# First-panel row sums moved from the scalar engine to the vector engine, with the h0 pipeline and the adjacency loads rescheduled

A Trainium2 kernel in raw Bass, reviewed for correctness before it was run.

## The reference

~~~python
import numpy as np
import jax
import jax.numpy as jnp
def _softmax(x, axis=-1):
    return jax.nn.softmax(x, axis=axis)
def _gelu(x):
    return jax.nn.gelu(x, approximate=True)
def _silu(x):
    return jax.nn.silu(x)
def _sigmoid(x):
    return jax.nn.sigmoid(x)
def _layernorm(x, axis=-1, eps=1e-05):
    m = jnp.mean(x, axis=axis, keepdims=True)
    v = jnp.var(x, axis=axis, keepdims=True)
    return (x - m) / jnp.sqrt(v + eps)
def _scatter_add(tgt, idx, src, axis=0):
    return tgt.at[idx].add(src)
def _segment_sum(src, seg, n):
    return jax.ops.segment_sum(src, seg, n)
kernel_name = 'mk_adj_preln_d4_adj_r2_9affea'
def setup_inputs(seed: int=0):
    np.random.seed(seed)
    _w = jnp.asarray
    def _rec_inputs():
        import jax
        import jax.numpy as jnp
        _gk = jax.random.key(seed)
        x = 0.0001732 + 1 * jax.random.normal(jax.random.fold_in(_gk, 1), (5120, 64), jnp.float32)
        _a = jax.random.bernoulli(jax.random.fold_in(_gk, 2), 0.00078125, (5120, 5120))
        _a = jnp.logical_or(_a, jnp.swapaxes(_a, -1, -2))
        _a = jnp.logical_or(_a, jnp.eye(5120, dtype=bool))
        _af = _a.astype(jnp.float32)
        _af = _af * jax.random.uniform(jax.random.fold_in(_gk, 3), (5120, 5120), jnp.float32, 0.05, 0.02)
        adj = _af
        return (x, adj)
    x, adj = _rec_inputs()
    def _L0_gnn_setup():
        import jax, jax.numpy as jnp
        import numpy as np
        N_USERS = 2048
        N_ITEMS = 3072
        EMB = 64
        LN_EPS = 1e-05
        key = jax.random.key(seed)
        ks = jax.random.split(key, 10)
        N = N_USERS + N_ITEMS
        ego = jax.random.normal(ks[0], (N, EMB), jnp.float32)
        adj = (jax.random.uniform(ks[1], (N, N), jnp.float32) < 0.01).astype(jnp.float32) * 0.02
        xav = float(np.sqrt(6.0 / (EMB + EMB)))
        W_u = jax.random.uniform(ks[2], (EMB, EMB), jnp.float32, -xav, xav)
        W_i = jax.random.uniform(ks[3], (EMB, EMB), jnp.float32, -xav, xav)
        diag_u = jax.random.uniform(ks[4], (N_USERS,), jnp.float32, 0.99, 1.01)
        diag_i = jax.random.uniform(ks[5], (N_ITEMS,), jnp.float32, 0.99, 1.01)
        par_u = jax.random.uniform(ks[6], (2,), jnp.float32, 0.0, 0.99)
        par_i = jax.random.uniform(ks[7], (2,), jnp.float32, 0.0, 0.99)
        ln_gamma = jnp.ones((EMB,), jnp.float32)
        ln_beta = jnp.zeros((EMB,), jnp.float32)
        return {'ego_embeddings': ego, 'adj': adj, 'W_u': W_u, 'diag_u': diag_u, 'par_u': par_u, 'W_i': W_i, 'diag_i': diag_i, 'par_i': par_i, 'ln_gamma': ln_gamma, 'ln_beta': ln_beta}
    _L0_gnn_all = _L0_gnn_setup()
    _L0_gnn_in = {k: v for k, v in _L0_gnn_all.items() if k in ('W_u', 'diag_u', 'par_u', 'W_i', 'diag_i', 'par_i', 'ln_gamma', 'ln_beta')}
    del _L0_gnn_all
    def _L1_gnn_setup():
        import jax, jax.numpy as jnp
        import numpy as np
        N = 5000
        DIM = 64
        F_CONST = 1.0
        B_CONST = 0.1
        R_CONST = 0.01
        key = jax.random.key(seed)
        k1, k2 = jax.random.split(key)
        t = jnp.zeros((1,), dtype=jnp.float32)
        x = jax.random.uniform(k1, (N, DIM), dtype=jnp.float32)
        A = jax.random.uniform(k2, (N, N), dtype=jnp.float32)
        return {'t': t, 'x': x, 'A': A}
    _L1_gnn_all = _L1_gnn_setup()
    _L1_gnn_in = {k: v for k, v in _L1_gnn_all.items() if k in ('t',)}
    del _L1_gnn_all
    def _L2_gnn_setup():
        import jax, jax.numpy as jnp
        import numpy as np
        N, IN_F, OUT_F, K = (8192, 64, 64, 4)
        key = jax.random.key(seed)
        k1, k2, k3 = jax.random.split(key, 3)
        x = jax.random.normal(k1, (N, IN_F), dtype=jnp.float32)
        L_scaled = jax.random.normal(k2, (N, N), dtype=jnp.float32) / np.sqrt(N)
        fan_in, fan_out = (K * IN_F, OUT_F)
        bound = np.sqrt(6.0 / (fan_in + fan_out))
        weight = jax.random.uniform(k3, (K, IN_F, OUT_F), dtype=jnp.float32, minval=-bound, maxval=bound)
        bias = jnp.zeros((OUT_F,), dtype=jnp.float32)
        return {'x': x, 'L_scaled': L_scaled, 'weight': weight, 'bias': bias}
    _L2_gnn_all = _L2_gnn_setup()
    _L2_gnn_in = {k: v for k, v in _L2_gnn_all.items() if k in ('weight', 'bias')}
    del _L2_gnn_all
    def _L3_gnn_setup():
        import jax, jax.numpy as jnp
        import numpy as np
        N, D_IN, D_OUT = (8192, 64, 64)
        AVG_DEG = 32.0
        L2_EPS = 1e-12
        key = jax.random.key(seed)
        kx, ka, kw, kb = jax.random.split(key, 4)
        X = jax.random.normal(kx, (N, D_IN), dtype=jnp.float32)
        adj = (jax.random.uniform(ka, (N, N)) < AVG_DEG / N).astype(jnp.float32)
        bound = 1.0 / np.sqrt(2 * D_IN)
        W = jax.random.uniform(kw, (2 * D_IN, D_OUT), dtype=jnp.float32, minval=-bound, maxval=bound)
        b = jax.random.uniform(kb, (D_OUT,), dtype=jnp.float32, minval=-bound, maxval=bound)
        return {'X': X, 'adj': adj, 'W': W, 'b': b}
    _L3_gnn_all = _L3_gnn_setup()
    _L3_gnn_in = {k: v for k, v in _L3_gnn_all.items() if k in ('W', 'b')}
    del _L3_gnn_all
    return {'x': x, 'adj': adj, 'L0_gnn_W_u': _L0_gnn_in['W_u'], 'L0_gnn_diag_u': _L0_gnn_in['diag_u'], 'L0_gnn_par_u': _L0_gnn_in['par_u'], 'L0_gnn_W_i': _L0_gnn_in['W_i'], 'L0_gnn_diag_i': _L0_gnn_in['diag_i'], 'L0_gnn_par_i': _L0_gnn_in['par_i'], 'L0_gnn_ln_gamma': _L0_gnn_in['ln_gamma'], 'L0_gnn_ln_beta': _L0_gnn_in['ln_beta'], 'L1_gnn_t': _L1_gnn_in['t'], 'L2_gnn_weight': _L2_gnn_in['weight'], 'L2_gnn_bias': _L2_gnn_in['bias'], 'L3_gnn_W': _L3_gnn_in['W'], 'L3_gnn_b': _L3_gnn_in['b']}
def reference(x, adj, L0_gnn_W_u, L0_gnn_diag_u, L0_gnn_par_u, L0_gnn_W_i, L0_gnn_diag_i, L0_gnn_par_i, L0_gnn_ln_gamma, L0_gnn_ln_beta, L1_gnn_t, L2_gnn_weight, L2_gnn_bias, L3_gnn_W, L3_gnn_b):
    import jax
    import jax.numpy as jnp
    def _L0_gnn_ref(ego_embeddings, adj, W_u, diag_u, par_u, W_i, diag_i, par_i, ln_gamma, ln_beta):
        import jax, jax.numpy as jnp
        import numpy as np
        N_USERS = 2048
        N_ITEMS = 3072
        EMB = 64
        LN_EPS = 1e-05
        nu = diag_u.shape[0]
        res = ego_embeddings
        ego_u = ego_embeddings[:nu]
        ego_i = ego_embeddings[nu:]
        u = par_u[0] * par_u[1] * (diag_u[:, None] * ego_u @ W_u) + ego_u
        i = par_i[0] * par_i[1] * (diag_i[:, None] * ego_i @ W_i) + ego_i
        e = jnp.concatenate([u, i], axis=0)
        h = adj @ (adj.T @ e)
        mu = jnp.mean(h, axis=-1, keepdims=True)
        var = jnp.var(h, axis=-1, keepdims=True)
        out = (h - mu) * jax.lax.rsqrt(var + LN_EPS) * ln_gamma + ln_beta + res
        return out
    def _L1_gnn_ref(t, x, A):
        import jax, jax.numpy as jnp
        import numpy as np
        N = 5000
        DIM = 64
        F_CONST = 1.0
        B_CONST = 0.1
        R_CONST = 0.01
        Ax = A @ x
        outer = R_CONST * jnp.sum(x * Ax, axis=1, keepdims=True)
        return F_CONST - B_CONST * x - outer
    def _L2_gnn_ref(x, L_scaled, weight, bias):
        import jax, jax.numpy as jnp
        import numpy as np
        N, IN_F, OUT_F, K = (8192, 64, 64, 4)
        Tx_prev2 = x
        Tx_prev1 = L_scaled @ x
        out = Tx_prev2 @ weight[0]
        if K > 1:
            out = out + Tx_prev1 @ weight[1]
        for k in range(2, K):
            Tx_curr = 2.0 * (L_scaled @ Tx_prev1) - Tx_prev2
            out = out + Tx_curr @ weight[k]
            Tx_prev2, Tx_prev1 = (Tx_prev1, Tx_curr)
        return out + bias
    def _L3_gnn_ref(X, adj, W, b):
        import jax, jax.numpy as jnp
        import numpy as np
        N, D_IN, D_OUT = (8192, 64, 64)
        AVG_DEG = 32.0
        L2_EPS = 1e-12
        deg = jnp.clip(jnp.sum(adj, axis=1, keepdims=True) + 1.0, 1.0, None)
        h_neigh = (adj @ X + X) / deg
        concat = jnp.concatenate([X, h_neigh], axis=1)
        z = concat @ W + b
        out = jax.nn.relu(z)
        norm = jnp.linalg.norm(out, axis=1, keepdims=True)
        return out / jnp.maximum(norm, L2_EPS)
    h = jnp.maximum(_layernorm(x, axis=-1), 0.0)
    x = x + _L0_gnn_ref(h, adj, L0_gnn_W_u, L0_gnn_diag_u, L0_gnn_par_u, L0_gnn_W_i, L0_gnn_diag_i, L0_gnn_par_i, L0_gnn_ln_gamma, L0_gnn_ln_beta)
    h = jnp.maximum(_layernorm(x, axis=-1), 0.0)
    x = x + _L1_gnn_ref(L1_gnn_t, h, adj)
    h = jnp.maximum(_layernorm(x, axis=-1), 0.0)
    x = x + _L2_gnn_ref(h, adj, L2_gnn_weight, L2_gnn_bias)
    h = jnp.maximum(_layernorm(x, axis=-1), 0.0)
    x = x + _L3_gnn_ref(h, adj, L3_gnn_W, L3_gnn_b)
    return x
_drawn_inputs = setup_inputs
def setup_inputs(seed=0):
    import zlib
    import numpy as np
    out = dict(_drawn_inputs(seed))
    spreads = {'L0_gnn_ln_gamma': (1.0, 0.2), 'L0_gnn_ln_beta': (0.0, 0.1), 'L2_gnn_bias': (0.0, 0.1)}
    factors = {'L0_gnn_diag_u': 8.0, 'L0_gnn_diag_i': 8.0, 'L3_gnn_b': 8.0}
    for name, (base, spread) in spreads.items():
        noise = np.random.default_rng([zlib.crc32(name.encode()), seed]).standard_normal(out[name].shape)
        drawn = base * np.exp(spread * noise) if base else spread * noise
        out[name] = jnp.asarray(drawn.astype(out[name].dtype))
    for name, factor in factors.items():
        out[name] = (out[name] * factor).astype(out[name].dtype)
    return out
~~~

## The kernel before

This version passed the check below.

Parts that the change does not touch are left out, as marked.

~~~python
from contextlib import ExitStack
import concourse.bass as bass
from concourse import mybir
P = 128
D = 64
BW = 512
Q = BW // P
N = 5120
NB = N // BW
NT = N // P
CH = 2 * Q
NC = NT // CH
NU = 2048
EPS = 1e-5
A_SLOTS = 5
SLOTS = A_SLOTS + NB
ORDER = [8, 9, 6, 7, 4, 5, 2, 3, 0, 1]
T_BANKS = (6, 7)
V_BANK = 5
ACC_BANKS = (5, 4, 3)
P1_BANK = 2
HT_BANK, AUX_BANK = 1, 0
ODD, EVEN, H1 = range(3)
ALU = mybir.AluOpType
F32 = mybir.dt.float32
AX = mybir.AxisListType
ACT = mybir.ActivationFunctionType
def half_rows(m):
    return list(range(NB)) if m % 2 else [0] + list(range(NB - 2, 0, -1)) if m == 4 else list(range(NB - 2, -1, -1))
def half_cols(m, i):
    return list(range(i)) if m % 2 else list(range(1, NB)) if (m, i) == (4, 0) else list(range(NB - 1, i, -1))
def end_order(n):
    if n % 2 == 0:
        return list(range(NB))
    return [0] + list(range(NB - 1, 0, -1)) if n == 5 else list(range(NB - 1, -1, -1))
PANELS = [(m, i) for m in range(5) for i in half_rows(m)]
def ended(n, i):
    return NB * (n - 2) + end_order(n).index(i) + 1
def saved(m, i):
    return (NB - 1) * m + (i if m % 2 else NB - 2 - i) + 1
def l_count(m, i):
    return NB * (m // 2) + i + 1
def plan_blocks():
    use, release, told = [], {}, {}
    n_off = 0
    for m, i in PANELS:
        cols = half_cols(m, i)
        if m % 2:
            cols.insert(len(cols) - 1 if m == 1 and cols else len(cols), i)
        for j in cols:
            use.append((m, i, j))
            if j != i:
                n_off += 1
                release[m, i, j], told[m, i, j] = len(use), ("blk_used", n_off)
        if m % 2 and i:
            release[m, i - 1, i - 1], told[m, i - 1, i - 1] = len(use), ("defer_done", l_count(m, i - 1))
        if (m, i) == (1, NB - 1):
# ... lines 58 to 62 left out
    wait = {s: told[holds[s]] for s in holds}
    free_at[NB - 1], wait[NB - 1] = -1, ("av_step", NC * (NB - 1) + 1)
    for s in range(NB, NB + A_SLOTS):
        free_at[s], wait[s] = -2, ("gathered", 0)
    plan = {b: (s, 0, None) for s, b in holds.items()}
# ... lines 68 to 77 left out
def graph_layers(nc, x, adj, W_u, diag_u, par_u, W_i, diag_i, par_i, ln_gamma, ln_beta, t, cheb_w, cheb_b,
                 sage_w, sage_b, out):
    with ExitStack() as ctx:
        def sb(name, shape):
            return ctx.enter_context(nc.sbuf_tensor(name, shape, F32))
        def sem(name):
            return ctx.enter_context(nc.semaphore(name))
        turned = nc.dram_tensor("turned", [NB, NB, P, Q * BW], F32).ap()
        pool = sb("pool", [P, SLOTS, Q, BW])
        X = sb("X", [P, NT, D])
        S = sb("S", [P, NT, 3, D])
        part = sb("part", [P, NB, BW])
        yT = sb("yT", [P, 2, BW])
        y1 = sb("y1", [P, 2, BW])
        hT = sb("hT", [D, 2, BW])
        g = sb("g", [P, 2, CH, D])
        tmp = sb("tmp", [P, CH, D])
        tmp2 = sb("tmp2", [P, CH, D])
        st1 = sb("st1", [P, CH])
        st2 = sb("st2", [P, CH])
        vT = yT
        minus_half = sb("minus_half", [P, CH])
        v_rows = part[:, 1, 0:Q * D].rearrange("p (q d) -> p q d", q=Q)
        w_ui = part[0:D, 2, 0:2 * D].rearrange("p (k d) -> p k d", k=2)
        diag_rows = part[0:NT, 3, 0:P]
        wc = part[:, 4, 0:4 * D].rearrange("p (k d) -> p k d", k=4)
        rowsum = sb("rowsum", [P, NT])
        rs_part = sb("rs_part", [P, NB, Q])
        rdeg = sb("rdeg", [P, NT])
        ident = sb("ident", [P, P])
# ... lines 108 to 120 left out
        ps = ctx.enter_context(nc.psum_tensor("ps", [P, 8, BW], F32))
# ... lines 122 to 124 left out
        consts = sem("consts")
        zeros = sem("zeros")
        a_in = [sem(f"a_in{s}") for s in range(A_SLOTS)]
        b_out = [sem(f"b_out{s}") for s in range(NB)]
        diag_turned = sem("diag_turned")
        h0_ready = sem("h0_ready")
        h0_turned = sem("h0_turned")
        h0_copied = sem("h0_copied")
        h0_w = sem("h0_w")
        e_ready = sem("e_ready")
        residual = sem("residual")
        acc_zero = sem("acc_zero")
        t_ready = sem("t_ready")
        even_copied = sem("even_copied")
        odd_copied = sem("odd_copied")
        a0_summed = sem("a0_summed")
        a_summed = sem("a_summed")
        rs_added = sem("rs_added")
        v_done = sem("v_done")
        vt_copied = sem("vt_copied")
        v_turned = sem("v_turned")
        v_ready = sem("v_ready")
        av_step = sem("av_step")
        gt_copied = sem("gt_copied")
        g_turned = sem("g_turned")
        g_ready = sem("g_ready")
        h_ready = sem("h_ready")
        h1_kept = sem("h1_kept")
        blk_in = [sem(f"blk_in{s}") for s in range(SLOTS)]
        blk_used = sem("blk_used")
        acc_done = sem("acc_done")
# ... lines 156 to 175 left out
        def block(s):
            return pool[:, s, :, :]
        def flat(s):
            return pool[:, s, :, :].rearrange("p q i -> p (q i)")
        def lane(odd):
            return slice(D, 2 * D) if odd else slice(0, D)
        def turned_panel(J, n):
            if isinstance(J, int):
                return turned[J, n]
            return turned.rearrange("a n p f -> (a n p) f")[bass.ds(J * (NB * P) + n * P, P), :]
        def h_chunk(j):
            return NC - j // 2
        block_ctx = ctx.enter_context(nc.Block())
        def store_out(sp, i):
            sp.wait_ge(fin_step, end_order(5).index(i) + 1)
            dst = out[i * BW:(i + 1) * BW, :].rearrange("(q p) d -> p q d", p=P)
            sp.dma_start(dst, X[:, Q * i:Q * i + Q, :]).then_inc(out_done, 16)
        @block_ctx.sync
        def _(sp):
            def load_a(J, k, j=0):
                s, n = k % A_SLOTS, ORDER[k]
                rows = adj[n * BW:(n + 1) * BW, J * BW:]
                src = rows[:, bass.ts(j, BW)].rearrange("(q p) j -> p q j", p=P)
                if J or k >= A_SLOTS:
                    served = NB * (J + j) + k - A_SLOTS + 1
                    sp.wait_ge(t_ready, Q * served)
                    if NB * J + k - A_SLOTS < NB:
                        sp.wait_ge(a0_summed, NB * J + k - A_SLOTS + 1)
                    else:
                        sp.wait_ge(a_summed, served)
                sp.dma_start(block(NB + s), src).then_inc(a_in[s], 16)
            def load_x(m):
                xr = x.rearrange("(t p) d -> p t d", p=P)
                sp.dma_start(X[:, CH * m:CH * m + CH, :], xr[:, CH * m:CH * m + CH, :]).then_inc(x_in[m], 16)
            load_x(NC - 1)
            sp.dma_start(w_ui[:, 0, :], W_u).then_inc(small_in, 16)
            sp.dma_start(w_ui[:, 1, :], W_i).then_inc(small_in, 16)
            sp.dma_start(diag_rows[0:NU // P, :], diag_u.rearrange("(t p) -> t p", p=P)).then_inc(small_in, 16)
            sp.dma_start(diag_rows[NU // P:, :], diag_i.rearrange("(t p) -> t p", p=P)).then_inc(small_in, 16)
            sp.dma_start(pars[:, 0:2], par_u.partition_broadcast(P)).then_inc(small_in, 16)
            sp.dma_start(pars[:, 2:4], par_i.partition_broadcast(P)).then_inc(small_in, 16)
            sp.dma_start(gamma8[:, :], ln_gamma.partition_broadcast(P)).then_inc(small_in, 16)
            sp.dma_start(beta[:, :], ln_beta.partition_broadcast(P)).then_inc(small_in, 16)
            sp.dma_start(b_cheb[:, :], cheb_b.partition_broadcast(P)).then_inc(small_in, 16)
            sp.dma_start(b_sage[:, :], sage_b.partition_broadcast(P)).then_inc(small_in, 16)
            for h in range(2):
                sp.dma_start(wc[lane(h), :, :], cheb_w.rearrange("k i o -> i k o")).then_inc(small_in, 16)
                sp.dma_start(r_sage[lane(h), :], sage_w[D:, :]).then_inc(small_in, 16)
            sp.dma_start(r_sage_aux[:, :, :], sage_w.rearrange("(k i) o -> i k o", k=2)).then_inc(small_in, 16)
            for k in range(NB):
                load_a(0, k)
                if k % 2 == 0 and k // 2 + 1 < NC:
                    load_x(NC - 2 - k // 2)
            for k in range(NB):
                load_a(1, k)
            with sp.Fori(0, NB - 2) as j:
                for k in range(NB):
                    load_a(2, k, j)
            for s in range(NB):
                sp.wait_ge(b_out[s], 16 * NB)
            for m, i, j in use:
                s, nth, wait = plan[m, i, j]
                if not nth:
                    continue
                if wait and wait[0] == "gathered":
                    sp.wait_ge(t_ready, Q * NB * NB)
                    sp.wait_ge(a_summed, NB * NB)
                else:
                    sp.wait_ge({"av_step": av_step, "blk_used": blk_used, "defer_done": defer_done}[wait[0]], wait[1])
                sp.dma_start(flat(s), turned[j, i]).then_inc(blk_in[s], 16)
            for i in end_order(5):
                store_out(sp, i)
            sp.wait_ge(out_done, 16 * NB)
        @block_ctx.gpsimd
        def _(pool_eng):
            steps = [0]
            def step(ins):
                steps[0] += 1
                ins.then_inc(consts_step, 1)
                pool_eng.wait_ge(consts_step, steps[0])
            nc.gpsimd.memset(part[:, 0, :], 0.0).then_inc(zeros, 1)
            step(nc.gpsimd.memset(ident[:, :], 0.0))
            step(nc.gpsimd.affine_select(out=ident[:, :], in_=ident[:, :], compare_op=ALU.not_equal, fill=1.0,
# ... lines 259 to 268 left out
            for k in range(4 * NC + 2 * NB):
                if k == NC:
                    pool_eng.wait_ge(h0_ready, NC)
                    step(nc.gpsimd.tensor_tensor(X[:, :, :], X[:, :, :], S[:, :, EVEN, :], ALU.add))
                    nc.gpsimd.tensor_tensor(X[:, :, :], X[:, :, :], beta[:, :].unsqueeze(1).to_broadcast([P, NT, D]),
                                            ALU.add).then_inc(residual, 1)
                m2 = st2[:, 0:CH if k < 4 * NC else Q]
                pool_eng.wait_ge(root_asked, k + 1)
                nc.gpsimd.tensor_tensor(m2, m2, minus_half[:, 0:m2.shape[1]], ALU.pow).then_inc(root_done, 1)
        @block_ctx.tensor
        def _(pe):
            mm = nc.tensor.matmul
            def turn_h0(s):
                m = NC - 1 - s
                pe.wait_ge(h0_ready, s + 1)
                for k in range(CH):
                    ins = nc.tensor.transpose(ps[0:D, k // Q, (k % Q) * P:(k % Q + 1) * P],
                                              S[:, CH * m + k, EVEN, :], ident[:, :])
                ins.then_inc(h0_turned, 1)
                pe.wait_ge(h0_copied, s + 1)
                if s:
                    pe.wait_ge(e_ready, s)
                for k in range(CH):
                    ins = mm(ps[:, 2, D * k:D * k + D], hT[:, k // Q, (k % Q) * P:(k % Q + 1) * P],
                             w_ui[:, int(m >= NU // (CH * P)), :], start=True, stop=True)
                ins.then_inc(h0_w, 1)
            def add_v(J, k):
                pe.wait_ge(a_in[k % A_SLOTS], 16 * (2 * J + k // A_SLOTS + 1))
                for q in range(Q):
                    ins = mm(ps[lane(q % 2), V_BANK, :], S[:, Q * ORDER[k] + q, ODD, :], pool[:, NB + k % A_SLOTS, q, :],
                             start=(k == 0 and q < 2), stop=(k == NB - 1 and q >= 2), skip_group_check=True)
                if k == NB - 1:
                    ins.then_inc(v_done, 1)
            def turn_tiles(J, k, g, first):
                for qj in (2 * g, 2 * g + 1):
                    c = Q * k + qj
                    if c >= 2 or not first:
                        pe.wait_ge((even_copied, odd_copied)[c % 2], 2 * NB * J + c // 2)
                    for qi in range(Q):
                        ins = nc.tensor.transpose(ps[:, T_BANKS[c % 2], qi * P:(qi + 1) * P],
                                                  pool[:, NB + k % A_SLOTS, qi, qj * P:(qj + 1) * P], ident[:, :])
                    ins.then_inc(t_ready, 1)
            def turn_v(J):
                pe.wait_ge(even_copied, 2 * NB * J + 2 * NB - 1)
                pe.wait_ge(vt_copied, J + 1)
                for q in range(Q):
                    ins = mm(ps[:, T_BANKS[0], D * q:D * q + D], vT[:, 0, q * P:(q + 1) * P], fold[:, :],
                             start=True, stop=True)
                ins.then_inc(v_turned, 1)
                pe.wait_ge(v_ready, J + 1)
            def add_av(m, q0, q1):
                for q in range(q0, q1):
                    for n in (2 * m, 2 * m + 1):
                        ins = mm(ps[lane(n % 2), m, :], v_rows[:, q, :], pool[:, n, q, :],
                                 start=False, stop=False, skip_group_check=True)
                if q1 == Q:
                    ins.then_inc(av_step, 1)
            def panel(J, first):
                for s in range(NC):
                    m = NC - 1 - s
                    if first:
                        if s == 0:
                            turn_h0(0)
                        pe.wait_ge(e_ready, s + 1)
                    k = 2 * s
                    add_v(J, k)
                    turn_tiles(J, k, 0, first)
                    add_v(J, k + 1)
                    turn_tiles(J, k, 1, first)
                    if s < NC - 1:
                        if not first:
                            add_av(m - 1, 0, Q // 2)
                        turn_tiles(J, k + 1, 0, first)
                        if first:
                            turn_h0(s + 1)
                        else:
                            add_av(m - 1, Q // 2, Q)
                        turn_tiles(J, k + 1, 1, first)
                    else:
                        turn_tiles(J, k + 1, 0, first)
                        if first:
                            pe.wait_ge(zeros, 1)
                            for c in range(NC):
                                for h in range(2):
                                    mm(ps[lane(h), c, :], part[:, 0, 0:D], part[:, 0, :], start=True, stop=False,
                                       skip_group_check=True)
                        turn_v(J)
                        turn_tiles(J, k + 1, 1, first)
                        add_av(NC - 1, 0, Q)
            pe.wait_ge(consts, 1)
            pe.wait_ge(small_in, 16 * 15)
            nc.tensor.transpose(ps[:, 3, 0:NT], diag_rows[:, :], ident[0:NT, 0:NT]).then_inc(diag_turned, 1)
            panel(0, True)
            with pe.Fori(1, NB) as J:
                panel(J, False)
            pe.wait_ge(even_copied, 2 * NB * NB)
            pe.wait_ge(odd_copied, 2 * NB * NB)
            def turn_av(k):
# ... lines 367 to 369 left out
                for q in range(Q):
                    ins = nc.tensor.transpose(ps[:, T_BANKS[k % 2], q * P:(q + 1) * P],
                                              yT[:, k % 2, q * P:(q + 1) * P], ident[:, :])
                ins.then_inc(g_turned, 1)
# ... lines 374 to 378 left out
            def wait_block(m, i, j):
                s, nth, _ = plan[m, i, j]
                if nth:
                    pe.wait_ge(blk_in[s], 16 * nth)
                return pool[:, s, :, :]
            def bank_of(m, i):
                return ACC_BANKS[PANELS.index((m, i)) % len(ACC_BANKS)]
            def wait_bank(m, i):
# ... lines 387 to 391 left out
                else:
# ... lines 393 to 395 left out
                    if m0 == 4:
                        pe.wait_ge(y_upper, half_rows(4).index(r) + 1)
                    elif m0 % 2 and r == NB - 1:
                        pe.wait_ge(y_ready, ended(m0 + 2, r))
                    else:
                        pe.wait_ge(part_saved, saved(m0, r))
            def operands(t):
                return S[:, t, ODD:EVEN + 1, :].rearrange("p k d -> p (k d)")
            def off_diagonal(m, i, j, used=True):
                cols = half_cols(m, i)
                start, stop = j == cols[0], j == cols[-1] and m % 2 == 0
                b = wait_block(m, i, j)
                if start:
# ... lines 409 to 413 left out
                for q in range(Q):
                    if m == 4:
                        ins = mm(ps[lane(q % 2), bank_of(m, i), :], S[:, Q * j + q, ODD, :], b[:, q, :],
                                 start=start and q < 2, stop=stop and q >= 2, skip_group_check=True)
                    else:
                        ins = mm(ps[:, bank_of(m, i), :], operands(Q * j + q), b[:, q, :],
                                 start=start and q == 0, stop=stop and q == Q - 1, skip_group_check=True)
                if used:
                    ins.then_inc(blk_used, 1)
            def add_p1(i, j):
# ... lines 424 to 429 left out
                for q in range(Q):
                    ins = mm(ps[lane(q % 2), P1_BANK, :], S[:, Q * j + q, H1, :], b[:, q, :],
                             start=j == 0 and q < 2, stop=j == i and q >= 2, skip_group_check=True)
                if j == i:
                    ins.then_inc(p1_done, 1)
# ... lines 435 to 484 left out
            def aux_mul(u):
# ... lines 486 to 490 left out
                for q in range(Q):
                    h, rows_q = hT[:, u % 2, q * P:(q + 1) * P], ps[:, AUX_BANK, P * q:P * (q + 1)]
                    if u < NB:
                        mm(rows_q[:, 0:D], h, r_aux[:, :], start=True, stop=True)
                        ins = mm(rows_q[:, D:], y1[:, u % 2, q * P:(q + 1) * P], fold[:, :], start=True, stop=True)
                    else:
                        ins = mm(rows_q, h, r_sage_aux[:, :, :].rearrange("p k d -> p (k d)"), start=True, stop=True)
                ins.then_inc(aux_done, 1)
            pe.wait_ge(consts, 2)
# ... lines 500 to 507 left out
            for i in half_rows(1):
                if i == 1:
                    end_p2(0)
                elif i:
                    off_diagonal(1, i, 0, used=False)
                    end_p2(i - 1)
                for j in range(i):
# ... lines 515 to 530 left out
            for i in half_rows(2):
                for idx, j in enumerate(half_cols(2, i)):
                    off_diagonal(2, i, j)
                    if idx == 0 and i < NB - 2:
                        end_rows(3, i + 1)
            end_rows(3, 0)
            for i in half_rows(3):
                if i == 1:
                    end_rows(4, 0)
                for j in half_cols(3, i):
                    off_diagonal(3, i, j)
                    if j == 0 and i > 1:
                        end_rows(4, i - 1)
                on_diagonal(3, i)
            for k, i in enumerate(half_rows(4)):
                for idx, j in enumerate(half_cols(4, i)):
                    off_diagonal(4, i, j)
                    if idx == 0 and k == 0:
                        end_rows(4, NB - 1)
                        aux_turn(NB)
# ... lines 551 to 554 left out
                        aux_mul(NB + k)
                        end_rows(5, end_order(5)[k])
                        aux_turn(NB + k + 1)
                if k == 0:
                    on_diagonal(3, NB)
                    aux_mul(NB)
            aux_mul(2 * NB - 1)
            end_rows(5, end_order(5)[-1])
        @block_ctx.scalar
        def _(act):
            def copy_h0(s):
                act.wait_ge(h0_turned, s + 1)
                if s:
                    act.wait_ge(h0_w, s)
                nc.scalar.copy(hT[:, :, :], ps[0:D, 0:2, :]).then_inc(h0_copied, 1)
            def sum_row_tile(k, q):
                if q == 0:
                    act.wait_ge(a_in[k % A_SLOTS], 16 * (k // A_SLOTS + 1))
                    if k:
                        act.wait_ge(a0_summed, k)
                t = Q * ORDER[k] + q
                ins = nc.scalar.activation(part[:, 5 + q, :], pool[:, NB + k % A_SLOTS, q, :], ACT.Copy,
                                           accum_out=rowsum[:, t:t + 1])
                if q == Q - 1:
                    ins.then_inc(a0_summed, 1)
            def panel(J, first):
                for k in range(NB):
                    s, n = k // 2, ORDER[k]
                    if first and k == 0:
                        copy_h0(0)
                    if not first:
                        act.wait_ge(av_step, NC * J - (NC - 1 - s))
                        act.wait_ge(b_out[n], 16 * J)
                    for qj in range(Q):
                        c = Q * k + qj
                        if qj % 2 or first:
                            act.wait_ge(t_ready, Q * NB * J + c + 1)
                            nc.scalar.copy(pool[:, n, qj, :], ps[:, T_BANKS[qj % 2], :]).then_inc(
                                (even_copied, odd_copied)[qj % 2], 1)
                        if first:
                            sum_row_tile(k, qj)
                        if first and k % 2 and qj == 1 and s < NC - 1:
                            copy_h0(s + 1)
                        if c == Q * NB - 7:
                            act.wait_ge(v_done, J + 1)
                            nc.scalar.copy(vT[:, 0, :], ps[:, V_BANK, :]).then_inc(vt_copied, 1)
                    act.wait_ge(even_copied, 2 * NB * J + 2 * k + 2)
                    act.wait_ge(odd_copied, 2 * NB * J + 2 * k + 2)
                    act.dma_start(turned_panel(J, n), flat(n)).then_inc(b_out[n], 16)
            panel(0, True)
            with act.Fori(1, NB) as J:
                panel(J, False)
            def copy_gt(k):
                act.wait_ge(av_step, NC * (NB - 1) + k + 1)
                if k >= 2:
                    act.wait_ge(g_turned, k - 1)
                nc.scalar.copy(yT[:, k % 2, :], ps[:, NC - 1 - k, :]).then_inc(gt_copied, 1)
            def copy_g(k):
                act.wait_ge(g_turned, k + 1)
                if k >= 2:
                    act.wait_ge(h_ready, k - 1)
                nc.scalar.copy(g[:, k % 2, :, :].rearrange("p (b q) d -> p b q d", b=2),
                               ps[:, T_BANKS[k % 2], :].rearrange("p (q b d) -> p b q d", q=Q, b=2)).then_inc(g_ready, 1)
            for k in range(NC):
                copy_gt(k)
# ... lines 620 to 624 left out
            def save(m, i):
                if m % 2:
                    act.wait_ge(defer_done, l_count(m, i))
                    if m == 1:
                        act.wait_ge(y1_ready, i + 1)
                    h = lane(0)
                else:
                    act.wait_ge(blk_used, used_no[m, i, i + 1])
                    h = lane(1) if m else slice(0, P)
                nc.scalar.copy(part[h, i, :], ps[h, acc_bank(m, i), :]).then_inc(part_saved, 1)
            def upper_p1(i):
                act.wait_ge(p1_done, i + 1)
                if i >= 2:
                    act.wait_ge(aux_done, i - 1)
                nc.scalar.copy(y1[lane(1), i % 2, :], ps[lane(1), P1_BANK, :]).then_inc(y1_upper, 1)
            def upper_p5(i):
                c = ended(5, i)
                act.wait_ge(rows_ready, c - 2)
                act.wait_ge(blk_used, used_no[4, i, half_cols(4, i)[-1]])
                nc.scalar.copy(yT[lane(1), c % 2, :], ps[lane(1), acc_bank(4, i), :]).then_inc(y_upper, 1)
            def copy_ht(u):
                act.wait_ge(ht_done, u + 1)
                if u >= 2:
                    act.wait_ge(aux_done, u - 1)
                nc.scalar.copy(hT[:, u % 2, :], ps[0:D, HT_BANK, :]).then_inc(ht_copied, 1)
            def keep_h1(k):
                act.wait_ge(h_ready, k + 1)
                c = slice(CH * (NC - 1 - k), CH * (NC - k))
                nc.scalar.copy(S[:, c, H1, :], S[:, c, ODD, :]).then_inc(h1_kept, 1)
            for k, i in enumerate(half_rows(0)):
# ... lines 655 to 668 left out
            for k, i in enumerate(end_order(5)):
                copy_ht(NB + k)
                if i < NB - 1:
                    upper_p5(i)
                act.wait_ge(aux_done, NB + k + 1)
                if k >= 2:
                    act.wait_ge(fin_step, k - 1)
                nc.scalar.copy(g[:, k % 2, :, :].rearrange("p t d -> p (t d)"), ps[:, AUX_BANK, :]).then_inc(aux_read, 1)
        @block_ctx.vector
        def _(dve):
# ... lines 679 to 688 left out
            def cols(stat, t):
                return stat.unsqueeze(2).to_broadcast([P, t, D])
            def rows(vecs, t):
                return vecs.unsqueeze(1).to_broadcast([P, t, D])
            def normalise(src, dst, scale, t):
                a, b, m1, m2 = tmp[:, 0:t, :], tmp2[:, 0:t, :], st1[:, 0:t], st2[:, 0:t]
                step(vec.tensor_reduce(m1, src, AX.X, ALU.add))
                step(vec.scalar_tensor_tensor(out=a, in0=cols(m1, t), scalar=-1.0 / D, in1=src, op0=ALU.mult, op1=ALU.add))
                step(vec.tensor_tensor(b, a, a, ALU.mult))
                step(vec.tensor_reduce(m2, b, AX.X, ALU.add))
# ... lines 699 to 701 left out
                return vec.tensor_tensor(dst, a, cols(m2, t), ALU.mult)
            def relu_norm(src, dst, t):
                return normalise(src, dst, lambda a: vec.tensor_scalar(a, a, 8.0, 0.0, ALU.mult, ALU.max), t)
            def make_h0(s):
                m = NC - 1 - s
                c = slice(CH * m, CH * m + CH)
                dve.wait_ge(x_in[m], 16)
                relu_norm(X[:, c, :], S[:, c, EVEN, :], CH).then_inc(h0_ready, 1)
                dve.wait_ge(h0_ready, s + 1)
            def make_e(s):
                m = NC - 1 - s
                c = slice(CH * m, CH * m + CH)
                dve.wait_ge(h0_w, s + 1)
                step(vec.tensor_tensor(tmp[:, :, :], ps[:, 2, :].rearrange("p (t d) -> p t d", t=CH),
                                       cols(cdiag[:, c], CH), ALU.mult))
                vec.tensor_tensor(S[:, c, ODD, :], tmp[:, :, :], S[:, c, EVEN, :], ALU.add).then_inc(e_ready, 1)
                dve.wait_ge(e_ready, s + 1)
            def scale_diag():
                dve.wait_ge(small_in, 16 * 15)
                step(vec.tensor_tensor(cpar[:, :], pars[:, 0:4:2], pars[:, 1:4:2], ALU.mult))
                dve.wait_ge(diag_turned, 1)
                nu = NU // P
                step(vec.tensor_scalar(cdiag[:, 0:nu], ps[:, 3, 0:nu], cpar[:, 0:1], None, ALU.mult))
                step(vec.tensor_scalar(cdiag[:, nu:], ps[:, 3, nu:NT], cpar[:, 1:2], None, ALU.mult))
                step(vec.tensor_scalar(gamma8[:, :], gamma8[:, :], 8.0, None, ALU.mult))
            def panel(J):
                for k in range(NB):
                    s, n = k // 2, ORDER[k]
                    dve.wait_ge(av_step, NC * J - (NC - 1 - s))
                    dve.wait_ge(b_out[n], 16 * J)
                    for h in range(2):
                        c = Q * k + 2 * h
                        if c == Q * NB - 2:
                            copy_v(J)
                        dve.wait_ge(t_ready, Q * NB * J + c + 1)
                        vec.tensor_copy(pool[:, n, 2 * h, :], ps[:, T_BANKS[0], :]).then_inc(even_copied, 1)
                        if h == 0:
                            dve.wait_ge(a_in[k % A_SLOTS], 16 * (2 * J + k // A_SLOTS + 1))
                            if k:
                                dve.wait_ge(rs_added, NB * (J - 1) + k)
                        ins = vec.tensor_reduce(rs_part[:, n, 2 * h:2 * h + 2],
                                                pool[:, NB + k % A_SLOTS, 2 * h:2 * h + 2, :], AX.X, ALU.add)
                    ins.then_inc(a_summed, 1)
                    dve.wait_ge(a_summed, NB * J + k + 1)
                    r = rowsum[:, Q * n:Q * n + Q]
                    vec.tensor_tensor(r, r, rs_part[:, n, :], ALU.add).then_inc(rs_added, 1)
                dve.wait_ge(rs_added, NB * J)
            def copy_v(J):
                dve.wait_ge(v_turned, J + 1)
                vec.tensor_copy(part[:, 1, 0:Q * D], ps[:, T_BANKS[0], 0:Q * D]).then_inc(v_ready, 1)
            make_h0(0)
            scale_diag()
            for s in range(NC):
                make_e(s)
                if s + 1 < NC:
                    make_h0(s + 1)
            copy_v(0)
            dve.wait_ge(a0_summed, NB)
            vec.memset(rs_part[:, :, :], 0.0).then_inc(a_summed, NB)
            dve.wait_ge(a_summed, NB)
            with dve.Fori(1, NB) as J:
                panel(J)
            dve.wait_ge(rs_added, NB * (NB - 1))
            step(vec.tensor_scalar(rdeg[:, :], rowsum[:, :], 1.0, 1.0, ALU.add, ALU.max))
            step(vec.reciprocal(rdeg[:, :], rdeg[:, :]))
            dve.wait_ge(residual, 1)
            for k in range(NC):
                c = slice(CH * (NC - 1 - k), CH * (NC - k))
                x_c, h1 = X[:, c, :], S[:, c, ODD, :]
                dve.wait_ge(g_ready, k + 1)
                step(normalise(g[:, k % 2, :, :], tmp[:, :, :],
                               lambda a: vec.tensor_tensor(a, a, rows(gamma8[:, :], CH), ALU.mult), CH))
                step(vec.tensor_tensor(x_c, x_c, tmp[:, :, :], ALU.add))
                step(relu_norm(x_c, h1, CH))
                step(vec.scalar_tensor_tensor(out=x_c, in0=h1, scalar=-0.1, in1=x_c, op0=ALU.mult, op1=ALU.add))
                relu_norm(x_c, S[:, c, EVEN, :], CH).then_inc(h_ready, 1)
                dve.wait_ge(h_ready, k + 1)
            def end_p1(i):
# ... lines 780 to 783 left out
                if i < NB - 1:
                    dve.wait_ge(part_saved, saved(0, i))
                    vec.tensor_tensor(y1[lane(0), i % 2, :], acc, part[lane(0), i, :], ALU.add).then_inc(y1_ready, 1)
                else:
                    vec.tensor_copy(y1[lane(0), i % 2, :], acc).then_inc(y1_ready, 1)
            def end_sum(n, i):
                c = ended(n, i)
                h = lane(n % 2 == 0)
                m = n - 1
                if n % 2 and i == NB - 1:
                    m -= 1
                    dve.wait_ge(defer_done, l_count(m, i))
# ... lines 796 to 802 left out
                if i < NB - 1:
                    dve.wait_ge(part_saved, saved(m - 1, i))
                    vec.tensor_tensor(yT[h, c % 2, :], acc, part[h, i, :], ALU.add).then_inc(y_ready, 1)
                else:
                    vec.tensor_copy(yT[h, c % 2, :], acc).then_inc(y_ready, 1)
            def end_layer(n, i):
                c = ended(n, i)
                ti = slice(Q * i, Q * i + Q)
                x_i, odd, even = X[:, ti, :], S[:, ti, ODD, :], S[:, ti, EVEN, :]
                r = ps[:, T_BANKS[c % 2], :].rearrange("p (q k d) -> p q k d", q=Q, k=2)
                r0, r1 = r[:, :, 0, :], r[:, :, 1, :]
                a, b, m1 = tmp[:, 0:Q, :], tmp2[:, 0:Q, :], st1[:, 0:Q]
# ... lines 815 to 828 left out
                else:
# ... lines 830 to 834 left out
                    step(vec.tensor_tensor(a, a, gi[:, :, 0, :], ALU.add))
                    step(vec.tensor_tensor(a, a, rows(b_sage[:, :], Q), ALU.add))
                    step(vec.tensor_scalar(a, a, 0.0, None, ALU.max))
                    step(vec.tensor_tensor(b, a, a, ALU.mult))
# ... lines 839 to 846 left out
            def add_aux(i):
# ... lines 848 to 856 left out
                step(vec.tensor_tensor(x_i, x_i, cols(m1, Q), ALU.add))
                step(vec.tensor_tensor(x_i, x_i, rows(b_cheb[:, :], Q), ALU.add))
            dve.wait_ge(h1_kept, NC)
            for i in range(NB):
# ... lines 861 to 881 left out
_INS = ["x", "adj", "L0_gnn_W_u", "L0_gnn_diag_u", "L0_gnn_par_u", "L0_gnn_W_i", "L0_gnn_diag_i", "L0_gnn_par_i",
        "L0_gnn_ln_gamma", "L0_gnn_ln_beta", "L1_gnn_t", "L2_gnn_weight", "L2_gnn_bias", "L3_gnn_W", "L3_gnn_b"]
def kernel(**inputs):
# ... lines 885 to 890 left out
    for name in _INS:
        a = _np.ascontiguousarray(inputs[name])
        arrays[f"in_{name}"] = a
        args.append(nc.dram_tensor(f"in_{name}", a.shape, _mybir.dt.from_np(a.dtype), kind="ExternalInput").ap())
    args.append(nc.dram_tensor("out", (N, D), F32, kind="ExternalOutput").ap())
# ... lines 896 to 899 left out
~~~

## The change

The first column panel's adjacency row sums are now computed on the vector engine by the same `tensor_reduce` and add that later panels use. In the column panels the scalar engine's compute is then left with PSUM copies only. The h0 transpose is split from its weight product so that PE places a group of adjacency transposes between the two, and the vector engine prepares the next chunk's `e` and `h0` between row-sum blocks. With one row-sum semaphore for all panels, the sync engine loads panels 1 to 9 in a single loop.

~~~diff
--- before.py
+++ after.py
@@ -23,9 +23,8 @@
 ODD, EVEN, H1 = range(3)
 ALU = mybir.AluOpType
 F32 = mybir.dt.float32
 AX = mybir.AxisListType
-ACT = mybir.ActivationFunctionType
 def half_rows(m):
     return list(range(NB)) if m % 2 else [0] + list(range(NB - 2, 0, -1)) if m == 4 else list(range(NB - 2, -1, -1))
 def half_cols(m, i):
     return list(range(i)) if m % 2 else list(range(1, NB)) if (m, i) == (4, 0) else list(range(NB - 1, i, -1))
@@ -136,9 +135,8 @@
         acc_zero = sem("acc_zero")
         t_ready = sem("t_ready")
         even_copied = sem("even_copied")
         odd_copied = sem("odd_copied")
-        a0_summed = sem("a0_summed")
         a_summed = sem("a_summed")
         rs_added = sem("rs_added")
         v_done = sem("v_done")
         vt_copied = sem("vt_copied")
@@ -191,19 +189,15 @@
             dst = out[i * BW:(i + 1) * BW, :].rearrange("(q p) d -> p q d", p=P)
             sp.dma_start(dst, X[:, Q * i:Q * i + Q, :]).then_inc(out_done, 16)
         @block_ctx.sync
         def _(sp):
-            def load_a(J, k, j=0):
+            def load_a(J, k, first, j=0):
                 s, n = k % A_SLOTS, ORDER[k]
-                rows = adj[n * BW:(n + 1) * BW, J * BW:]
-                src = rows[:, bass.ts(j, BW)].rearrange("(q p) j -> p q j", p=P)
-                if J or k >= A_SLOTS:
-                    served = NB * (J + j) + k - A_SLOTS + 1
-                    sp.wait_ge(t_ready, Q * served)
-                    if NB * J + k - A_SLOTS < NB:
-                        sp.wait_ge(a0_summed, NB * J + k - A_SLOTS + 1)
-                    else:
-                        sp.wait_ge(a_summed, served)
+                rows = adj[n * BW:(n + 1) * BW, 0 if first else BW:]
+                src = rows[:, bass.ts(J if first else j, BW)].rearrange("(q p) j -> p q j", p=P)
+                if not (first and k < A_SLOTS):
+                    sp.wait_ge(t_ready, Q * (NB * J + k - A_SLOTS + 1))
+                    sp.wait_ge(a_summed, NB * J + k - A_SLOTS + 1)
                 sp.dma_start(block(NB + s), src).then_inc(a_in[s], 16)
             def load_x(m):
                 xr = x.rearrange("(t p) d -> p t d", p=P)
                 sp.dma_start(X[:, CH * m:CH * m + CH, :], xr[:, CH * m:CH * m + CH, :]).then_inc(x_in[m], 16)
@@ -222,16 +216,14 @@
                 sp.dma_start(wc[lane(h), :, :], cheb_w.rearrange("k i o -> i k o")).then_inc(small_in, 16)
                 sp.dma_start(r_sage[lane(h), :], sage_w[D:, :]).then_inc(small_in, 16)
             sp.dma_start(r_sage_aux[:, :, :], sage_w.rearrange("(k i) o -> i k o", k=2)).then_inc(small_in, 16)
             for k in range(NB):
-                load_a(0, k)
+                load_a(0, k, True)
                 if k % 2 == 0 and k // 2 + 1 < NC:
                     load_x(NC - 2 - k // 2)
-            for k in range(NB):
-                load_a(1, k)
-            with sp.Fori(0, NB - 2) as j:
+            with sp.Fori(0, NB - 1) as j:
                 for k in range(NB):
-                    load_a(2, k, j)
+                    load_a(j + 1, k, False, j)
             for s in range(NB):
                 sp.wait_ge(b_out[s], 16 * NB)
             for m, i, j in use:
                 s, nth, wait = plan[m, i, j]
@@ -284,8 +276,10 @@
                 for k in range(CH):
                     ins = nc.tensor.transpose(ps[0:D, k // Q, (k % Q) * P:(k % Q + 1) * P],
                                               S[:, CH * m + k, EVEN, :], ident[:, :])
                 ins.then_inc(h0_turned, 1)
+            def mul_h0(s):
+                m = NC - 1 - s
                 pe.wait_ge(h0_copied, s + 1)
                 if s:
                     pe.wait_ge(e_ready, s)
                 for k in range(CH):
@@ -328,21 +322,24 @@
                     m = NC - 1 - s
                     if first:
                         if s == 0:
                             turn_h0(0)
+                            mul_h0(0)
                         pe.wait_ge(e_ready, s + 1)
                     k = 2 * s
                     add_v(J, k)
+                    if first and s < NC - 1:
+                        turn_h0(s + 1)
                     turn_tiles(J, k, 0, first)
+                    if first and s < NC - 1:
+                        mul_h0(s + 1)
                     add_v(J, k + 1)
                     turn_tiles(J, k, 1, first)
                     if s < NC - 1:
                         if not first:
                             add_av(m - 1, 0, Q // 2)
                         turn_tiles(J, k + 1, 0, first)
-                        if first:
-                            turn_h0(s + 1)
-                        else:
+                        if not first:
                             add_av(m - 1, Q // 2, Q)
                         turn_tiles(J, k + 1, 1, first)
                     else:
                         turn_tiles(J, k + 1, 0, first)
@@ -566,18 +563,8 @@
                 act.wait_ge(h0_turned, s + 1)
                 if s:
                     act.wait_ge(h0_w, s)
                 nc.scalar.copy(hT[:, :, :], ps[0:D, 0:2, :]).then_inc(h0_copied, 1)
-            def sum_row_tile(k, q):
-                if q == 0:
-                    act.wait_ge(a_in[k % A_SLOTS], 16 * (k // A_SLOTS + 1))
-                    if k:
-                        act.wait_ge(a0_summed, k)
-                t = Q * ORDER[k] + q
-                ins = nc.scalar.activation(part[:, 5 + q, :], pool[:, NB + k % A_SLOTS, q, :], ACT.Copy,
-                                           accum_out=rowsum[:, t:t + 1])
-                if q == Q - 1:
-                    ins.then_inc(a0_summed, 1)
             def panel(J, first):
                 for k in range(NB):
                     s, n = k // 2, ORDER[k]
                     if first and k == 0:
@@ -586,16 +573,14 @@
                         act.wait_ge(av_step, NC * J - (NC - 1 - s))
                         act.wait_ge(b_out[n], 16 * J)
                     for qj in range(Q):
                         c = Q * k + qj
+                        if first and c % CH == 0 and s < NC - 1:
+                            copy_h0(s + 1)
                         if qj % 2 or first:
                             act.wait_ge(t_ready, Q * NB * J + c + 1)
                             nc.scalar.copy(pool[:, n, qj, :], ps[:, T_BANKS[qj % 2], :]).then_inc(
                                 (even_copied, odd_copied)[qj % 2], 1)
-                        if first:
-                            sum_row_tile(k, qj)
-                        if first and k % 2 and qj == 1 and s < NC - 1:
-                            copy_h0(s + 1)
                         if c == Q * NB - 7:
                             act.wait_ge(v_done, J + 1)
                             nc.scalar.copy(vT[:, 0, :], ps[:, V_BANK, :]).then_inc(vt_copied, 1)
                     act.wait_ge(even_copied, 2 * NB * J + 2 * k + 2)
@@ -723,46 +708,49 @@
                 nu = NU // P
                 step(vec.tensor_scalar(cdiag[:, 0:nu], ps[:, 3, 0:nu], cpar[:, 0:1], None, ALU.mult))
                 step(vec.tensor_scalar(cdiag[:, nu:], ps[:, 3, nu:NT], cpar[:, 1:2], None, ALU.mult))
                 step(vec.tensor_scalar(gamma8[:, :], gamma8[:, :], 8.0, None, ALU.mult))
-            def panel(J):
+            def panel(J, first):
+                if first:
+                    make_h0(0)
+                    scale_diag()
+                    make_e(0)
+                    make_h0(1)
                 for k in range(NB):
                     s, n = k // 2, ORDER[k]
-                    dve.wait_ge(av_step, NC * J - (NC - 1 - s))
-                    dve.wait_ge(b_out[n], 16 * J)
+                    if not first:
+                        dve.wait_ge(av_step, NC * J - (NC - 1 - s))
+                        dve.wait_ge(b_out[n], 16 * J)
                     for h in range(2):
                         c = Q * k + 2 * h
                         if c == Q * NB - 2:
                             copy_v(J)
-                        dve.wait_ge(t_ready, Q * NB * J + c + 1)
-                        vec.tensor_copy(pool[:, n, 2 * h, :], ps[:, T_BANKS[0], :]).then_inc(even_copied, 1)
+                        if not first:
+                            dve.wait_ge(t_ready, Q * NB * J + c + 1)
+                            vec.tensor_copy(pool[:, n, 2 * h, :], ps[:, T_BANKS[0], :]).then_inc(even_copied, 1)
                         if h == 0:
                             dve.wait_ge(a_in[k % A_SLOTS], 16 * (2 * J + k // A_SLOTS + 1))
-                            if k:
-                                dve.wait_ge(rs_added, NB * (J - 1) + k)
+                            if not first:
+                                dve.wait_ge(rs_added, NB * J - (NB - 1 - k))
                         ins = vec.tensor_reduce(rs_part[:, n, 2 * h:2 * h + 2],
                                                 pool[:, NB + k % A_SLOTS, 2 * h:2 * h + 2, :], AX.X, ALU.add)
                     ins.then_inc(a_summed, 1)
                     dve.wait_ge(a_summed, NB * J + k + 1)
                     r = rowsum[:, Q * n:Q * n + Q]
                     vec.tensor_tensor(r, r, rs_part[:, n, :], ALU.add).then_inc(rs_added, 1)
-                dve.wait_ge(rs_added, NB * J)
+                    if first and k % 2 == 0:
+                        if s < NC - 1:
+                            make_e(s + 1)
+                        if s < NC - 2:
+                            make_h0(s + 2)
             def copy_v(J):
                 dve.wait_ge(v_turned, J + 1)
                 vec.tensor_copy(part[:, 1, 0:Q * D], ps[:, T_BANKS[0], 0:Q * D]).then_inc(v_ready, 1)
-            make_h0(0)
-            scale_diag()
-            for s in range(NC):
-                make_e(s)
-                if s + 1 < NC:
-                    make_h0(s + 1)
-            copy_v(0)
-            dve.wait_ge(a0_summed, NB)
-            vec.memset(rs_part[:, :, :], 0.0).then_inc(a_summed, NB)
-            dve.wait_ge(a_summed, NB)
+            step(vec.memset(rowsum[:, :], 0.0))
+            panel(0, True)
             with dve.Fori(1, NB) as J:
-                panel(J)
-            dve.wait_ge(rs_added, NB * (NB - 1))
+                panel(J, False)
+            dve.wait_ge(rs_added, NB * NB)
             step(vec.tensor_scalar(rdeg[:, :], rowsum[:, :], 1.0, 1.0, ALU.add, ALU.max))
             step(vec.reciprocal(rdeg[:, :], rdeg[:, :]))
             dve.wait_ge(residual, 1)
             for k in range(NC):
~~~

## The check

The check is the build for the chip, then a run in the instruction-level simulator with its race detector on. The run must end, and the outputs must be finite and agree with the reference within bounds. The ways it can end:

A. it passes
B. a data race: two accesses to the same memory (SBUF, PSUM or DRAM) that nothing orders, a PSUM bank conflict among them
C. a semaphore race: a wait that different increments can meet, or an increment or clear that is not ordered with a wait and can change what the wait sees
D. deadlock or hang: instructions wait on each other for ever, whether the build finds the cycle, the simulator stops, or the run times out
E. NaN or inf turns up in an output or on the way
F. wrong values: finite, but they differ from the reference by more than the check allows
G. a read of memory that was never written or still holds another tile's data, or an access out of bounds
H. the build refuses the kernel: no space, an operand or instruction that the hardware rules do not allow, or a check of the builder such as low-precision accumulation
I. the chip stops the program with an error

## The review, before the run

**Order between engines in panel 0 (deadlock).**
- PE runs `turn_h0(0)`, `mul_h0(0)`, the wait on `e_ready` 1, `add_v(0,0)`, `turn_h0(1)`, tiles c=0 and 1, `mul_h0(1)`.
- ACT runs `copy_h0(0)`, then at c=0 `copy_h0(1)`, which needs `h0_turned` 2 and `h0_w` 1. Both are issued before PE needs `h0_copied` 2.
- `c % CH == 0 and s < NC - 1` fires at c=0, 8, 16, 24, giving copies 1 to 4. PE's turns 1 to 4 sit just before the same tiles.
- DVE makes h0(0), e(0), h0(1) before its loop. It then makes e(s+1) after blocks k=0, 2, 4, 6 and h0(s+2) after blocks k=0, 2, 4. PE at step s needs `h0_ready` s+2 and `e_ready` s+1, and both come from blocks k ≤ 2s-2 or from before the loop.
- x chunk 0 is loaded after `load_a(0,6)`, which needs `t_ready` 8 and `a_summed` 2. DVE wants that chunk only after block 4, so there is no cycle.
- At k=9, h=1 DVE stops in `copy_v(0)` with `a_summed` at 9. PE needs no panel-1 block to reach `turn_v(0)`, so this clears.

**PSUM banks.**
- Banks 0 and 1: `turn_h0(s+1)` follows `mul_h0(s)`, which waited `h0_copied, s + 1`, so ACT's read is over.
- Bank 2: `mul_h0(s)` waits `e_ready, s`, so `make_e(s-1)` has finished reading it.
- The zeroing matmuls on banks 0 to 4 come after `e_ready` 5 and `h0_copied` 5.
- Banks 6 and 7 keep the old handshake. In panel 0 every tile copy is ACT's. DVE's first even copy needs `t_ready` 41, and PE gives that only after `even_copied` 20.
- Bank 5 is unchanged.

**hT.** `copy_h0(s)` waits `h0_w, s`, so the previous product has read hT.

**A slots.**
- Reuse waits for `t_ready >= Q*(NB*J+k-4)` and `a_summed >= NB*J+k-4`.
- `add_v` of a block precedes its last transpose in PE order, so `t_ready` covers both PE reads. `a_summed` covers DVE's read. ACT no longer reads A.
- Both waiters on `a_in` have passed before the next DMA on that slot is issued, so no wait can be met by a later increment.

**Counts.**
- `a_summed` gets 10 per panel, 100 in all, which matches the later wait for `NB * NB`. The old memset increment of NB is gone along with the need for it.
- `rs_added` also gets 100, matching the new final wait.
- `root_asked` still sees five h0 normalisations first, so the Pool branch at k == NC is still correct.

**Row sums, the place that deserves the least trust.**
- The in-loop wait is now `NB * J - (NB - 1 - k)`, which is 10(J-1)+k+1. That is exactly the completion of the previous panel's add for the same n.
- It orders the overwrite of `rs_part[:, n]` and the next read-modify-write of the same `rowsum` columns. For J=1, k=0 it is 1; for J=9, k=9 it is 90.
- In panel 0 every n is fresh and `rowsum` is zeroed under `step`, so no wait is needed.
- The `a_summed` wait still separates the reduce from the add. Dropping the end-of-panel wait therefore loses no needed edge.

**DVE scratch.** In panel 0 DVE uses `tmp`, `tmp2`, `st1` and `st2` only inside `make_h0` and `make_e`, each of which ends by waiting on its own semaphore. The reduces do not touch them.

**Load indices.** The first panel reads columns 0 to 511. Afterwards `adj[..., BW:]` is 4608 wide and j runs 0 to 8, ending at 4608. J=j+1 agrees with the loops on PE, ACT and DVE.

**Numerics.** The sum stays fp32 and only its grouping changes.

**Residual risk.** A left-out line could still name `a0_summed` or `ACT`, though nothing shown does.

Chances: A 93%, B 2%, C 1%, D 1%, E 0.5%, F 1%, G 0.5%, H 1%, I 0%.
Forecast: A.

## The result

The version passed the check.

## Why

The pass means that no lasting wait cycle, no race the detector reports and no out-of-bounds error arose. The reasons below are read from the code.

**The h0 hand-over in panel 0.** Code order on PE at step s is `add_v(J, k)`, `turn_h0(s + 1)`, tiles 8s and 8s+1, `mul_h0(s + 1)`, then `add_v(J, k + 1)` and the other six tiles. On ACT, `copy_h0(s + 1)` now stands before the `t_ready` wait of tile 8s, through `c % CH == 0 and s < NC - 1`. PE needs `h0_copied` s+2 only after tile 8s+1, and ACT gives it as soon as the turn is done and `h0_w` is s+1.

A slip here would hang. Suppose ACT had kept its old place, after the copy of tile 8s+5. On PE, `mul_h0(s + 1)` stands before tile 8s+2. PE would wait there for `h0_copied`, while ACT, still short of that place, waited for `t_ready` 8s+3, which PE gives only later (not run).

**The DVE order.** `make_h0(1)` stands before the block loop, so PE's `turn_h0(1)` finds `h0_ready` 2. In the loop, `make_e(s + 1)` needs `h0_w` s+2, whose h0 chunk was made one round earlier. With `make_h0(s + 1)` placed after `make_e(s + 1)` instead, DVE would wait for a product whose input it had not made (not run). `h0_ready` 5 comes after block 4 and `e_ready` 5 after block 6, both without need of panel 1.

**Banks 0 to 2 and hT.** `pe.wait_ge(h0_copied, s + 1)` keeps the next turn off banks 0 and 1. `pe.wait_ge(e_ready, s)` keeps the next product off bank 2, and `act.wait_ge(h0_w, s)` guards hT. None of these lines changed value. Only their places moved.

**The A slots.** A load for panel J, block k reuses the slot of global block NB*J + k - 5. It waits for `t_ready` Q*(NB*J + k - 4) and `a_summed` NB*J + k - 4. For J=1, k=0 these are 24 and 6, which is block 5 of panel 0, the last user of slot 0. `a_summed` rises once per block in every panel, so one formula serves every load that reuses a slot. PE's `add_v` reads come before the last transpose of the block, and ACT no longer reads the slots.

**Row sums.** `rs_added` now counts panel 0 too, so block k of panel J-1 is increment 10(J-1) + k + 1. The wait `NB * J - (NB - 1 - k)` is exactly that number. It orders both the overwrite of `rs_part[:, n, :]` and the next update of the same `rowsum` columns. The old expression `NB * (J - 1) + k`, kept beside the new count, would stop one add short, so that wait would order neither (not run). The Trainium skill's page "VectorE: DVE Perf Modes" says that program order does not make a read-after-write safe between two consecutive instructions on that engine, which is the case of the reduce and the add that the `a_summed` wait separates.

Panel 0 adds into `rowsum`, where ACT used to write it, so `step(vec.memset(rowsum[:, :], 0.0))` is needed. Without it the adds would read memory never written (not run). The last wait is `NB * NB`, the full 100.

**Load indices.** The shifted view is 4608 columns wide and j runs 0 to 8, so the last slice ends at 4608. J = j + 1 keeps the semaphore counts in step with the panel.

**Left open.** No version with one of these lines removed was run, so the need for each rests on counting. The left-out lines cannot be counted here. The build does settle that no code that ran still names `a0_summed` or `ACT`. Nothing printed gives the time before or after.

## On a chip

The pass is from the simulator only, and no chip run is shown. The Trainium skill's page "PSUM — Partial Sum Buffer" says that two engines on one bank and quadrant at once raise an error on the chip. By the code, the waits counted above keep the moved h0 accesses to banks 0 to 2 apart whatever the timing, but speed and the last bits of the row sums there remain unmeasured.

## The review in hindsight

The review was right. The deciding step was laying PE, ACT and DVE side by side in panel 0: "copies 1 to 4. PE's turns 1 to 4 sit just before the same tiles", together with the finding that `e_ready` s+1 and `h0_ready` s+2 "come from blocks k ≤ 2s-2 or from before the loop". That closed the hang, which a slip in moving three parts of one pipeline can cause.

The second deciding step was turning the new `rs_added` wait into a count, 10(J-1)+k+1, and matching it to the add of the same n in the previous panel. It also saw that panel 0 needs no such wait, because every n is fresh and `rowsum` is zeroed first. The total of 100 was checked for both row-sum semaphores.

The one doubt left, a left-out line that might still name a removed symbol, could not be closed from the printed lines and was rightly given little weight.

## What to carry to other kernels

When an extra loop trip starts to feed an existing semaphore, recompute every wait on it from the new first increment, as `rs_added` needed here; `a_summed` kept its counts, because the old memset had already added NB for panel 0. When work moves between engines, write each engine's order for one trip side by side and check that every wait is met by something earlier on the other engine. When an accumulator's first value came from a plain write that is removed, look for the initialisation that replaces it and for what orders it before the first add.
